# Probability-buffer recycling and schedule draining before the attention-output transpose in a hand-scheduled transformer layer

A Trainium2 kernel in raw Bass, reviewed for correctness before it was run.

## The reference

~~~python
import numpy as np
import jax
import jax.numpy as jnp
def _softmax(x, axis=-1):
    return jax.nn.softmax(x, axis=axis)
def _gelu(x):
    return jax.nn.gelu(x, approximate=True)
def _silu(x):
    return jax.nn.silu(x)
def _sigmoid(x):
    return jax.nn.sigmoid(x)
def _layernorm(x, axis=-1, eps=1e-05):
    m = jnp.mean(x, axis=axis, keepdims=True)
    v = jnp.var(x, axis=axis, keepdims=True)
    return (x - m) / jnp.sqrt(v + eps)
def _scatter_add(tgt, idx, src, axis=0):
    return tgt.at[idx].add(src)
def _segment_sum(src, seg, n):
    return jax.ops.segment_sum(src, seg, n)
kernel_name = 'mk_seq_postln_d1_jaxref_r4_7abe9d'
def setup_inputs(seed: int=0):
    np.random.seed(seed)
    _w = jnp.asarray
    def _L0_attn_setup():
        import math
        import jax, jax.numpy as jnp
        import numpy as np
        B, T, D_MODEL, N_HEADS = (2, 512, 256, 16)
        HEAD_DIM = D_MODEL // N_HEADS
        def _alibi_slopes(n_heads: int) -> np.ndarray:
            def pow2(n):
                start = 2.0 ** (-(8.0 / n))
                return [start * start ** i for i in range(n)]
            if math.log2(n_heads).is_integer():
                s = pow2(n_heads)
            else:
                cp = 2 ** math.floor(math.log2(n_heads))
                base = pow2(cp)
                extra = pow2(2 * cp)[1::2]
                s = base + extra[:n_heads - cp]
            return np.asarray(s, dtype=np.float32)
        SLOPES = jnp.asarray(_alibi_slopes(N_HEADS))
        key = jax.random.key(seed)
        k1, k2, k3 = jax.random.split(key, 3)
        x = jax.random.normal(k1, (B, T, D_MODEL), dtype=jnp.float32)
        Wqkv = jax.random.normal(k2, (D_MODEL, 3 * D_MODEL), dtype=jnp.float32) * 0.02
        Wout = jax.random.normal(k3, (D_MODEL, D_MODEL), dtype=jnp.float32) * 0.02
        return {'x': x, 'Wqkv': Wqkv, 'Wout': Wout}
    _L0_attn_in = _L0_attn_setup()
    def _L0_ffn_setup():
        import jax, jax.numpy as jnp
        import numpy as np
        DIM = 256
        HIDDEN = 768
        SCALE = 1.0 / 127.0
        def _dequant(w_int, dtype):
            return w_int.astype(dtype) * jnp.asarray(SCALE, dtype)
        key = jax.random.key(seed)
        k_x, k_g, k_u, k_d = jax.random.split(key, 4)
        x = jax.random.normal(k_x, (4, 512, DIM), dtype=jnp.float32)
        w_gate = jax.random.randint(k_g, (HIDDEN, DIM), -127, 128, dtype=jnp.int32)
        w_up = jax.random.randint(k_u, (HIDDEN, DIM), -127, 128, dtype=jnp.int32)
        w_down = jax.random.randint(k_d, (DIM, HIDDEN), -127, 128, dtype=jnp.int32)
        return {'x': x, 'w_gate': w_gate, 'w_up': w_up, 'w_down': w_down}
    _L0_ffn_in = _L0_ffn_setup()
    _d = {'L0_attn_x': _L0_attn_in['x'], 'L0_attn_Wqkv': _L0_attn_in['Wqkv'], 'L0_attn_Wout': _L0_attn_in['Wout'], 'L0_ffn_w_gate': _L0_ffn_in['w_gate'], 'L0_ffn_w_up': _L0_ffn_in['w_up'], 'L0_ffn_w_down': _L0_ffn_in['w_down']}
    _x0 = _d['L0_attn_x']
    _d['L0_attn_x'] = jax.random.normal(jax.random.fold_in(jax.random.key(seed), 1), (32, 512, 256), dtype=_x0.dtype)
    del _x0
    return _d
def reference(L0_attn_x, L0_attn_Wqkv, L0_attn_Wout, L0_ffn_w_gate, L0_ffn_w_up, L0_ffn_w_down):
    def _L0_attn_ref(x, Wqkv, Wout):
        import math
        import jax, jax.numpy as jnp
        import numpy as np
        B, T, D_MODEL, N_HEADS = (2, 512, 256, 16)
        HEAD_DIM = D_MODEL // N_HEADS
        def _alibi_slopes(n_heads: int) -> np.ndarray:
            def pow2(n):
                start = 2.0 ** (-(8.0 / n))
                return [start * start ** i for i in range(n)]
            if math.log2(n_heads).is_integer():
                s = pow2(n_heads)
            else:
                cp = 2 ** math.floor(math.log2(n_heads))
                base = pow2(cp)
                extra = pow2(2 * cp)[1::2]
                s = base + extra[:n_heads - cp]
            return np.asarray(s, dtype=np.float32)
        SLOPES = jnp.asarray(_alibi_slopes(N_HEADS))
        Bc, Tc, Dc = x.shape
        qkv = x @ Wqkv
        q, k, v = jnp.split(qkv, 3, axis=-1)
        q = q.reshape(Bc, Tc, N_HEADS, HEAD_DIM)
        k = k.reshape(Bc, Tc, N_HEADS, HEAD_DIM)
        v = v.reshape(Bc, Tc, N_HEADS, HEAD_DIM)
        scale = 1.0 / math.sqrt(HEAD_DIM)
        logits = jnp.einsum('bihd,bjhd->bhij', q, k) * scale
        pos = jnp.arange(Tc, dtype=jnp.float32)
        rel = pos[None, :] - pos[:, None]
        logits = logits + SLOPES[None, :, None, None] * rel[None, None, :, :]
        causal = pos[:, None] >= pos[None, :]
        logits = jnp.where(causal[None, None, :, :], logits, -jnp.inf)
        attn = jax.nn.softmax(logits, axis=-1)
        out = jnp.einsum('bhij,bjhd->bihd', attn, v).reshape(Bc, Tc, Dc)
        return out @ Wout
    def _L0_ffn_ref(x, w_gate, w_up, w_down):
        import jax, jax.numpy as jnp
        import numpy as np
        DIM = 256
        HIDDEN = 768
        SCALE = 1.0 / 127.0
        def _dequant(w_int, dtype):
            return w_int.astype(dtype) * jnp.asarray(SCALE, dtype)
        wg = _dequant(w_gate, x.dtype)
        wu = _dequant(w_up, x.dtype)
        wd = _dequant(w_down, x.dtype)
        gate = jnp.einsum('bsd,hd->bsh', x, wg)
        up = jnp.einsum('bsd,hd->bsh', x, wu)
        h = jax.nn.silu(gate) * up
        return jnp.einsum('bsh,dh->bsd', h, wd)
    x = L0_attn_x
    x = _layernorm(x + _L0_attn_ref(x, L0_attn_Wqkv, L0_attn_Wout), axis=-1)
    x = _layernorm(x + _L0_ffn_ref(x, L0_ffn_w_gate, L0_ffn_w_up, L0_ffn_w_down), axis=-1)
    return x
_drawn_inputs = setup_inputs
def setup_inputs(seed=0):
    import zlib
    import numpy as np
    out = dict(_drawn_inputs(seed))
    spreads = {}
    factors = {}
    for name, (base, spread) in spreads.items():
        noise = np.random.default_rng([zlib.crc32(name.encode()), seed]).standard_normal(out[name].shape)
        drawn = base * np.exp(spread * noise) if base else spread * noise
        out[name] = jnp.asarray(drawn.astype(out[name].dtype))
    for name, factor in factors.items():
        out[name] = (out[name] * factor).astype(out[name].dtype)
    return out
~~~

## The kernel before

This version produced NaN or inf:

~~~text
NonfiniteError: work_bank1 has 16384 nan elements, 25%
~~~

~~~python
from contextlib import ExitStack
import numpy as np
import concourse.bass as bass
from concourse import mybir
F32 = mybir.dt.float32
F32R = mybir.dt.float32r
BF16 = mybir.dt.bfloat16
I32 = mybir.dt.int32
ALU = mybir.AluOpType
ACT = mybir.ActivationFunctionType
AX = mybir.AxisListType
P = 128
HEADS, HEAD_DIM = 16, 16
UNIT_HEADS = P // HEAD_DIM
GROUP = 4
SPLIT_ROWS = 4 * HEAD_DIM
ALIBI_ROWS = 4
MAX_ROWS = 2
PASS1_ROWS = 96
MAX_ROW = PASS1_ROWS
MIN_COLUMNS = 256
BANK = 512
PV_LAG = 5
LEAD = 3
PER_STEP = (1.45, 1.95)
MASKED = -3.0e38
EPS = 1e-5
W_SCALE = float(np.float32(1.0 / 127.0))
class Sem:
    def __init__(self, handle):
        self.handle, self.count = handle, 0
class Queue:
    def __init__(self):
        self.steps, self.reached = [], {}
    def wait(self, *marks):
        for sem, value in marks:
            if self.reached.get(sem, 0) < value:
                self.reached[sem] = value
                self.steps.append(lambda e, s=sem.handle, v=value: e.wait_ge(s, v))
    def put(self, instruction, sem=None, by=1):
        if sem is None:
            self.steps.append(instruction)
            return None
        self.steps.append(lambda e, f=instruction, s=sem.handle, n=by: f(e).then_inc(s, n))
        sem.count += by
        return (sem, sem.count)
    def play(self, engine):
        for step in self.steps:
            step(engine)
def alibi_slopes():
    start = 2.0 ** (-(8.0 / HEADS))
    return np.asarray([start * start ** i for i in range(HEADS)], dtype=np.float32)
def constants(tokens, scale):
    slopes = alibi_slopes() / np.float32(scale)
    slope_hi = (slopes.view(np.uint32) & np.uint32(0xFFFFF000)).view(np.float32)
    slope_lo = slopes - slope_hi
    position = np.arange(tokens, dtype=np.float32) - tokens // 2
    ones = np.ones(tokens, np.float32)
    rows = np.zeros((ALIBI_ROWS + MAX_ROWS, 2, HEADS, tokens), np.float32)
    for h in range(HEADS):
        rows[0, 0, h], rows[0, 1, h] = slope_hi[h] * ones, position
        rows[1, 0, h], rows[1, 1, h] = slope_lo[h] * ones, position
        rows[2, 0, h], rows[2, 1, h] = position, -slope_hi[h] * ones
        rows[3, 0, h], rows[3, 1, h] = position, -slope_lo[h] * ones
        rows[4, 1, h] = rows[5, 1, h] = -ones
    identity = np.eye(P, dtype=np.float32)
    mask = np.where(np.arange(P)[None, :] > np.arange(P)[:, None], np.float32(MASKED), np.float32(0))
    return rows, np.stack([identity, mask.astype(np.float32)], 1)
def build(nc, x, w_qkv, w_out, w_gate, w_up, w_down, edge_rows, squares, out):
    batches, tokens, dim = x.shape
    hidden = w_gate.shape[0]
    blocks = tokens // P
    kd = dim // P
    kh = hidden // P
    scale = HEAD_DIM ** -0.5
    units = batches * 2
    half_tokens = tokens // 2
    assert tokens == BANK and HEADS == 2 * UNIT_HEADS and kd == 2 and blocks == 4
    with ExitStack() as ctx:
        def sb(name, shape, dt=F32):
            return ctx.enter_context(nc.sbuf_tensor(name, shape, dt))
        def ps(name, shape, dt=F32):
            return ctx.enter_context(nc.psum_tensor(name, shape, dt))
        def sem(name):
            return Sem(ctx.enter_context(nc.semaphore(name)))
        wqkv_hi, wqkv_lo = sb("wqkv_hi", [P, kd, 3 * dim], F32R), sb("wqkv_lo", [P, kd, 3 * dim], F32R)
        wout_hi, wout_lo = sb("wout_hi", [P, kd, dim], F32R), sb("wout_lo", [P, kd, dim], F32R)
        wgate_t, wup_t = sb("wgate_t", [P, kd, hidden], F32R), sb("wup_t", [P, kd, hidden], F32R)
        wdown_t = sb("wdown_t", [P, kh, dim], F32R)
        ident = sb("ident", [P, P])
        ident_bf, mask_bf = sb("ident_bf", [P, P], BF16), sb("mask_bf", [P, P], BF16)
        minus_half = sb("minus_half", [P, blocks])
        q_rows = [sb(f"q_rows{i}", [P, UNIT_HEADS, tokens], F32R) for i in range(2)]
        k_rows = [sb(f"k_rows{i}", [P, UNIT_HEADS, tokens], F32R) for i in range(2)]
        staged = {n: sb(f"staged_{n}", [P, tokens], F32R) for n in ("q_hi", "q_lo", "k_hi", "k_lo")}
        v_ones = [sb(f"v_ones{i}", [P, blocks, HEADS, 2 * HEAD_DIM]) for i in range(2)]
        x_sb = sb("x_sb", [P, blocks, dim])
        xt_hi, xt_lo = sb("xt_hi", [P, kd, tokens], F32R), sb("xt_lo", [P, kd, tokens], F32R)
        probs = [sb(f"probs{i}", [P, GROUP, tokens]) for i in range(3)]
        row_max = [sb(f"row_max{i}", [P, blocks, UNIT_HEADS]) for i in range(2)]
        max_hi, max_lo = sb("max_hi", [UNIT_HEADS, tokens], F32R), sb("max_lo", [UNIT_HEADS, tokens], F32R)
        pv_t = [sb(f"pv_t{i}", [P, tokens]) for i in range(2)]
        rden = [sb(f"rden{i}", [P, blocks, GROUP]) for i in range(2)]
        attn = sb("attn", [P, blocks, dim])
        x1 = [sb(f"x1_{i}", [P, blocks, dim]) for i in range(2)]
        x1t_hi, x1t_lo = sb("x1t_hi", [P, kd, tokens], F32R), sb("x1t_lo", [P, kd, tokens], F32R)
        stats1, moments1 = sb("stats1", [P, blocks, 6]), sb("moments1", [P, blocks, 2])
        stats2, moments2 = sb("stats2", [P, 2, 6]), sb("moments2", [P, 2, 2])
        var1, rstd1 = sb("var1", [P, blocks]), sb("rstd1", [P, blocks])
        var2, rstd2 = sb("var2", [P, 2]), sb("rstd2", [P, 2])
        h_full = [sb(f"h_full{i}", [P, half_tokens]) for i in range(2)]
        h_hi, h_lo = sb("h_hi", [P, kh, half_tokens], F32R), sb("h_lo", [P, kh, half_tokens], F32R)
        result = [sb(f"result{i}", [P, 2, dim]) for i in range(2)]
        bounce = nc.dram_tensor("bounce", [2, 4, HEAD_DIM, UNIT_HEADS, tokens], F32, kind="Internal").ap()
        edge_copy = nc.dram_tensor("edge_copy", [ALIBI_ROWS + MAX_ROWS, 2, HEADS, tokens], F32, kind="Internal").ap()
        score_banks = [ps(f"score_bank{i}", [P, BANK]) for i in range(3)]
        max_banks = [ps(f"max_bank{i}", [P, BANK]) for i in range(2)]
        work_banks = [ps(f"work_bank{i}", [P, BANK]) for i in range(2)]
        pv_bank = ps("pv_bank", [P, BANK])
        pe, act, dve, pool, sp = Queue(), Queue(), Queue(), Queue(), Queue()
        s_const, s_weights = sem("s_const"), sem("s_weights")
        s_x, s_residual = sem("s_x"), [sem(f"s_residual{i}") for i in range(2)]
        s_spread = [sem(f"s_spread{i}") for i in range(2)]
        s_bounced = [sem(f"s_bounced{i}") for i in range(2)]
        s_edge = sem("s_edge")
        s_maxrow = [sem(f"s_maxrow{i}") for i in range(2)]
        s_store = [sem(f"s_store{i}") for i in range(2)]
        s_pe_work, s_pe_score, s_pe_pv = (sem(n) for n in ("s_pe_work", "s_pe_score", "s_pe_pv"))
        s_act, s_act_exp, s_dve, s_dve_max, s_pool = (sem(n) for n in ("s_act", "s_act_exp", "s_dve", "s_dve_max", "s_pool"))
        class Ring:
            def __init__(self, banks):
                self.banks, self.free, self.turn = banks, [[] for _ in banks], 0
            def take(self):
                i = self.turn % len(self.banks)
                self.turn += 1
                while self.free[i] is None:
                    pending.pop(0)[1]()
                pe.wait(*self.free[i])
                self.free[i] = None
                def release(*marks_):
                    self.free[i] = list(marks_)
                return release, self.banks[i]
        work, maxima, scores = Ring(work_banks), Ring(max_banks), Ring(score_banks)
        def mm(o, lhs, rhs, start, stop, sem=None, **kw):
            return pe.put(lambda e, o=o, l=lhs, r=rhs: e.matmul(o, l, r, start=start, stop=stop,
                                                                skip_group_check=True, **kw), sem)
        def transpose(o, i, sem=None):
            n = i.shape[0]
            return pe.put(lambda e: e.transpose(o, i, ident[0:n, 0:n]), sem)
        def split_out(release, bank, rows, hi, lo, made, free, then):
            src = bank[0:rows, :]
            act.wait(made, *free)
            hi_done = act.put(lambda e: e.activation(hi, src, ACT.Copy), s_act)
            def low():
                dve.wait(made, hi_done, *free)
                lo_done = dve.put(lambda e: e.tensor_tensor(lo, src, hi.bitcast(F32), ALU.subtract), s_dve)
                release(hi_done, lo_done)
                then(hi_done, lo_done)
            later(1, low)
        pending, clock = [], [0]
        def later(steps, f):
            pending.append((clock[0] + steps, f))
            pending.sort(key=lambda x: x[0])
        def tick():
            clock[0] += 1
            while pending and pending[0][0] <= clock[0]:
                pending.pop(0)[1]()
        def flush():
            while pending:
                pending.pop(0)[1]()
        def flat(buffer, size):
            dims = " ".join("abc"[:len(buffer.shape) - 1])
            return buffer[:].rearrange(f"p {dims} -> p ({dims})")[:, 0:size]
        raw_qkv = flat(probs[0], kd * 3 * dim).rearrange("p (k n) -> p k n", k=kd)
        raw_out = flat(attn, kd * dim).rearrange("p (k n) -> p k n", k=kd)
        gate_f = flat(probs[1], kh * dim).rearrange("p (t n) -> p t n", t=kh)
        up_f = flat(probs[2], kh * dim).rearrange("p (t n) -> p t n", t=kh)
        down_f = flat(v_ones[1], kd * hidden).rearrange("p (t n) -> p t n", t=kd)
        squares_sb = x1[0][:, 0:1, :].rearrange("p a (s n) -> p (a s) n", s=2)
        def load_x(b, target, arrived, *free):
            sp.wait(*free)
            return sp.put(lambda e: e.dma_start(target[:, :, :], x[b].rearrange("(t p) d -> p t d", p=P)), arrived, 16)
        sp.put(lambda e: e.dma_start(squares_sb, squares), s_const, 16)
        const_in = (s_const, s_const.count)
        for rows in q_rows + k_rows:
            zeroed = pool.put(lambda e, rows=rows: e.memset(rows[SPLIT_ROWS:, :, :].bitcast(F32), 0.0), s_pool)
        edges_in = sp.put(lambda e: e.dma_start(edge_copy, edge_rows), s_edge, 16)
        x_in = {0: load_x(0, x_sb, s_x)}
        sp.put(lambda e: e.dma_start(raw_qkv, w_qkv.rearrange("(k p) n -> p k n", p=P)), s_weights, 16)
        sp.put(lambda e: e.dma_start(raw_out, w_out.rearrange("(k p) n -> p k n", p=P)), s_weights, 16)
        sp.put(lambda e: e.dma_start(gate_f.bitcast(I32), w_gate.rearrange("(t p) n -> p t n", p=P)), s_weights, 16)
        sp.put(lambda e: e.dma_start(up_f.bitcast(I32), w_up.rearrange("(t p) n -> p t n", p=P)), s_weights, 16)
        sp.put(lambda e: e.dma_start(down_f.bitcast(I32), w_down.rearrange("(t p) n -> p t n", p=P)), s_weights, 16)
        weights_in = (s_weights, s_weights.count)
        sp.wait(edges_in, zeroed)
        for z in range(2):
            heads = slice(z * UNIT_HEADS, (z + 1) * UNIT_HEADS)
            for rows, row, side, first, n in ((q_rows[z], SPLIT_ROWS, 0, 0, ALIBI_ROWS), (k_rows[z], SPLIT_ROWS, 1, 0, ALIBI_ROWS),
                                              (k_rows[z], MAX_ROW, 1, ALIBI_ROWS, MAX_ROWS)):
                edges_done = sp.put(lambda e, rows=rows, row=row, side=side, first=first, n=n, heads=heads: e.dma_start(
                    rows[row:row + n, :, :].bitcast(F32), edge_copy[first:first + n, side, heads, :]), s_edge, 16)
        dve.wait(const_in)
        dve.put(lambda e: e.tensor_copy(ident[:, :], squares_sb[:, 0, :]), s_dve)
        dve.put(lambda e: e.tensor_copy(ident_bf[:, :], squares_sb[:, 0, :]), s_dve)
        dve.put(lambda e: e.tensor_copy(mask_bf[:, :], squares_sb[:, 1, :]), s_dve)
        dve.put(lambda e: e.memset(minus_half[:, :], -0.5), s_dve)
        ident_done = dve.put(lambda e: e.memset(v_ones[0][:, :, :, HEAD_DIM:], 1.0), s_dve)
        dve.wait(weights_in)
        hi = dve.put(lambda e: e.tensor_copy(wqkv_hi[:, :, :], raw_qkv), s_dve)
        hi2 = dve.put(lambda e: e.tensor_copy(wout_hi[:, :, :], raw_out), s_dve)
        dve.put(lambda e: e.tensor_copy(gate_f, gate_f.bitcast(I32)), s_dve)
        dve.put(lambda e: e.tensor_copy(up_f, up_f.bitcast(I32)), s_dve)
        as_float = dve.put(lambda e: e.tensor_copy(down_f, down_f.bitcast(I32)), s_dve)
        dve.wait(hi, hi2)
        dve.put(lambda e: e.tensor_tensor(wqkv_lo[:, :, :], raw_qkv, wqkv_hi[:, :, :].bitcast(F32), ALU.subtract), s_dve)
        wqkv_done = dve.put(lambda e: e.tensor_tensor(wout_lo[:, :, :], raw_out, wout_hi[:, :, :].bitcast(F32), ALU.subtract), s_dve)
        dve.wait(as_float)
        x1_done, residual_in = {}, {}
        ffn_weights_done, v_ones_done = [], []
        marks = {}
        def got(*keys):
            return [m for k in keys for m in (marks[k] if isinstance(marks[k], list) else [marks[k]])]
        def maybe(*keys):
            return [m for k in keys if k in marks for m in (marks[k] if isinstance(marks[k], list) else [marks[k]])]
        def transposed(src, dst_hi, dst_lo, ready, free, key):
            for c in range(kd):
                release, bank = work.take()
                pe.wait(*ready)
                for t in range(blocks):
                    made = transpose(bank[:, t * P:(t + 1) * P], src[:, t, c * P:(c + 1) * P],
                                     s_pe_work if t == blocks - 1 else None)
                marks[(key + "_read_src",)] = made
                def out_(release=release, bank=bank, c=c, made=made):
                    split_out(release, bank, P, dst_hi[:, c, :], dst_lo[:, c, :], made, free,
                              lambda a, d: marks.update({(key, c): [a, d]}))
                later(1, out_)
                yield
        def project(hf, u):
            for name, col in (("q", hf * P), ("k", dim + hf * P)):
                release, bank = work.take()
                pe.wait(*got(("xt", 0), ("xt", 1)), wqkv_done)
                terms = [(w, xx) for w, xx in ((wqkv_hi, xt_hi), (wqkv_hi, xt_lo), (wqkv_lo, xt_hi))]
                n = 0
                for w, xx in terms:
                    for c in range(kd):
                        made = mm(bank[:, :], w[:, c, col:col + P], xx[:, c, :], n == 0, n == 5,
                                  s_pe_work if n == 5 else None)
                        n += 1
                marks[("xt_read",)] = made
                def out_(release=release, bank=bank, name=name, made=made):
                    split_out(release, bank, P, staged[name + "_hi"][:, :], staged[name + "_lo"][:, :], made,
                              maybe(("staged_read", u - 1)), lambda a, d: marks.update({("staged", name): [a, d]}))
                later(1, out_)
                yield
        def values(b):
            for t0 in range(0, blocks, 2):
                release, bank = work.take()
                pe.wait(*got(("xt", 0), ("xt", 1)), wqkv_done)
                for t in range(2):
                    n = 0
                    for w, xx in ((wqkv_hi, xt_hi), (wqkv_lo, xt_hi), (wqkv_hi, xt_lo)):
                        for c in range(kd):
                            made = mm(bank[:, t * dim:(t + 1) * dim], xx[:, c, (t0 + t) * P:(t0 + t + 1) * P],
                                      w[:, c, 2 * dim:3 * dim], n == 0, n == 5, s_pe_work if (t, n) == (1, 5) else None)
                            n += 1
                marks[("xt_read",)] = made
                def out_(release=release, bank=bank, t0=t0, made=made):
                    act.wait(made, *maybe(("pv_done", 2 * b - 3)))
                    done = act.put(lambda e: e.activation(v_ones[b % 2][:, t0:t0 + 2, :, 0:HEAD_DIM],
                                                          bank[:, :].rearrange("p (t h d) -> p t h d", t=2, d=HEAD_DIM),
                                                          ACT.Copy), s_act)
                    release(done)
                    marks[("v", b, t0)] = done
                later(1, out_)
                yield
        def spread(u):
            z = u % 2
            names = ("q_hi", "q_lo", "k_hi", "k_lo")
            sp.wait(*got(("staged", "q"), ("staged", "k")), *maybe(("spread", u - 2)))
            for n, name in enumerate(names):
                last = sp.put(lambda e, n=n, name=name: e.dma_start(
                    bounce[z, n].rearrange("d h t -> h d t"), staged[name][:, :].bitcast(F32)), s_bounced[z], 16)
            marks[("staged_read", u)] = last
        def gather(u):
            z = u % 2
            sp.wait(edges_done, *got(("staged_read", u)), *maybe(("scores2", u - 2)))
            for rows, r0, n0, n in ((q_rows[z], 0, 0, 2), (q_rows[z], 2, 0, 2), (k_rows[z], 0, 2, 2),
                                    (k_rows[z], 2, 3, 1), (k_rows[z], 3, 2, 1)):
                last = sp.put(lambda e, rows=rows, r0=r0, n0=n0, n=n: e.dma_start(
                    rows[r0 * HEAD_DIM:(r0 + n) * HEAD_DIM, :, :].bitcast(F32),
                    bounce[z, n0:n0 + n].rearrange("n d h t -> (n d) h t")), s_spread[z], 16)
            marks[("spread", u)] = last
        def scores_max(u):
            q, k, m = q_rows[u % 2], k_rows[u % 2], row_max[u % 2]
            for h0 in range(0, UNIT_HEADS, GROUP):
                for qb in range(blocks):
                    n = (qb + 1) * P
                    width = max(n, MIN_COLUMNS)
                    heads = BANK // width
                    for h in range(h0, h0 + GROUP, heads):
                        release, bank = maxima.take()
                        pe.wait(*got(("spread", u)), ident_done)
                        for g in range(heads):
                            c0 = g * width
                            mm(bank[:, c0:c0 + width], q[0:PASS1_ROWS, h + g, qb * P:(qb + 1) * P],
                               k[0:PASS1_ROWS, h + g, 0:width], True, False)
                            made = mm(bank[:, c0 + n - P:c0 + n], ident_bf[:, :], mask_bf[:, :], False, True,
                                      s_pe_work if g == heads - 1 else None)
                        def out_(release=release, bank=bank, h=h, n=n, width=width, heads=heads, qb=qb, made=made):
                            dve.wait(made, *maybe(("max_read", u - 2)))
                            done = dve.put(lambda e: e.tensor_reduce(
                                m[:, qb, h:h + heads], bank[:, 0:heads * width].rearrange("p (h n) -> p h n", n=width)[:, :, 0:n],
                                AX.X, ALU.max), s_dve_max)
                            release(done)
                            marks[("max", u)] = done
                        later(1, out_)
                        yield
        def max_rows(u):
            flush()
            release, bank = work.take()
            pe.wait(*got(("max", u)))
            for qb in range(blocks):
                made = transpose(bank[0:UNIT_HEADS, qb * P:(qb + 1) * P], row_max[u % 2][:, qb, :],
                                 s_pe_work if qb == blocks - 1 else None)
            marks[("max_read", u)] = made
            both = []
            split_out(release, bank, UNIT_HEADS, max_hi[:, :], max_lo[:, :], made, maybe(("maxrow", u - 1)),
                      lambda a, d: both.extend([a, d]))
            flush()
            sp.wait(*both, *maybe(("scores2", u - 2)))
            for r, src in enumerate((max_hi, max_lo)):
                last = sp.put(lambda e, r=r, src=src: e.dma_start(
                    q_rows[u % 2][MAX_ROW + r:MAX_ROW + r + 1, :, :].bitcast(F32), src[:, :].bitcast(F32)),
                    s_maxrow[u % 2], 16)
            marks[("maxrow", u)] = last
            yield
        probs_free, probs_next = [[wqkv_done], None, None], [0]
        def attend(u):
            b, hf = u // 2, u % 2
            q, k, v = q_rows[hf], k_rows[hf], v_ones[b % 2]
            for g in range(UNIT_HEADS // GROUP):
                for j in range(blocks):
                    n = tokens - j * P
                    width = max(n, MIN_COLUMNS)
                    skip = width - n
                    heads = BANK // width
                    slot = probs_next[0] % 3
                    probs_next[0] += 1
                    state = {"exps": None}
                    free = ffn_weights_done if probs_free[slot] is None else list(probs_free[slot])
                    for h in range(0, GROUP, heads):
                        release, bank = scores.take()
                        pe.wait(*got(("maxrow", u)))
                        for e_ in range(heads):
                            hh = g * GROUP + h + e_
                            c0 = e_ * width
                            mm(bank[:, c0:c0 + width], k[:, hh, j * P:(j + 1) * P],
                               q[:, hh, tokens - width:tokens], True, False)
                            made = mm(bank[:, c0 + skip:c0 + skip + P], mask_bf[:, :], ident_bf[:, :], False, True,
                                      s_pe_score if e_ == heads - 1 else None)
                        marks[("scores2", u)] = made
                        def exp_(release=release, bank=bank, h=h, n=n, width=width, skip=skip, heads=heads, slot=slot, made=made, free=free, state=state):
                            act.wait(made, *free)
                            done = act.put(lambda e: e.activation(
                                probs[slot][:, h:h + heads, 0:n], bank[:, 0:heads * width].rearrange("p (h n) -> p h n", n=width)[:, :, skip:],
                                ACT.Exp, scale=scale), s_act_exp)
                            release(done)
                            state["exps"] = done
                        later(1, exp_)
                        yield
                    def pv_(g=g, j=j, n=n, slot=slot, state=state):
                        pe.wait(state["exps"], *got(("v", b, (j // 2) * 2)), *v_ones_done)
                        if j == 0:
                            pe.wait(*maybe(("pv_bank_free",)))
                        for h in range(GROUP):
                            done = mm(pv_bank[32 * h:32 * h + 32, j * P:tokens], v[:, j, hf * UNIT_HEADS + g * GROUP + h, :],
                                      probs[slot][:, h, 0:n], j == 0, j == blocks - 1,
                                      s_pe_pv if h == GROUP - 1 else None, tile_position=(0, 32 * h))
                        probs_free[slot] = [done]
                        marks[("pv_done", u)] = done
                    later(PV_LAG, pv_)
                def normalise(g=g):
                    z = g % 2
                    act.wait(*got(("pv_done", u)), *maybe(("pv_t_read", z)))
                    copied = act.put(lambda e: e.activation(pv_t[z][:, :], pv_bank[:, :], ACT.Copy), s_act)
                    marks[("pv_bank_free",)] = copied
                    later(3, lambda: divide(g, z, copied))
                def divide(g, z, copied):
                    release, bank = work.take()
                    pe.wait(copied)
                    for t in range(blocks):
                        made = transpose(bank[:, t * P:(t + 1) * P], pv_t[z][:, t * P:(t + 1) * P],
                                         s_pe_work if t == blocks - 1 else None)
                    marks[("pv_t_read", z)] = made
                    later(1, lambda: divide_out(g, z, release, bank, made))
                def divide_out(g, z, release, bank, made):
                    both = bank[:, :].rearrange("p (t h c) -> p t h c", t=blocks, c=2 * HEAD_DIM)
                    dve.wait(made, *maybe(("rden_read", z)))
                    inverse = dve.put(lambda e: e.reciprocal(rden[z][:, :, :], both[:, :, :, HEAD_DIM]), s_dve)
                    dve.wait(inverse, *maybe(("attn_read",)))
                    c0 = (hf * UNIT_HEADS + g * GROUP) * HEAD_DIM
                    r = rden[z][:, :, :]
                    wide = bass.AP(tensor=r.tensor, offset=r.offset, ap=[list(a) for a in r.ap] + [[0, HEAD_DIM]])
                    o = attn[:, :, c0:c0 + GROUP * HEAD_DIM].rearrange("p t (h d) -> p t h d", d=HEAD_DIM)
                    last = None
                    for t in range(blocks):
                        last = dve.put(lambda e, t=t: e.tensor_tensor(o[:, t], both[:, t, :, 0:HEAD_DIM], wide[:, t], ALU.mult), s_dve)
                    marks[("rden_read", z)] = last
                    release(inverse, last)
                    marks[("attn", b)] = last
                later(PV_LAG + 3, normalise)
        def project_out(b):
            for t0 in range(0, blocks, 2):
                release, bank = work.take()
                pe.wait(*got(("attn_t", 0), ("attn_t", 1)), wqkv_done)
                for t in range(2):
                    n = 0
                    for w, a in ((wout_hi, xt_hi), (wout_lo, xt_hi), (wout_hi, xt_lo)):
                        for c in range(kd):
                            made = mm(bank[:, t * dim:(t + 1) * dim], a[:, c, (t0 + t) * P:(t0 + t + 1) * P],
                                      w[:, c, :], n == 0, n == 5, s_pe_work if (t, n) == (1, 5) else None)
                            n += 1
                marks[("attn_t_read",)] = made
                def out_(release=release, bank=bank, t0=t0, made=made):
                    dve.wait(made, residual_in[b])
                    added = dve.put(lambda e: e.tensor_tensor(
                        x1[b % 2][:, t0:t0 + 2, :], bank[:, :].rearrange("p (t d) -> p t d", t=2),
                        x1[b % 2][:, t0:t0 + 2, :], ALU.add), s_dve)
                    release(added)
                    dve.wait(added)
                    for t in range(t0, t0 + 2):
                        stat = dve.put(lambda e, t=t: e.bn_stats(stats1[:, t, :], x1[b % 2][:, t, :]), s_dve)
                    dve.wait(stat)
                    for t in range(t0, t0 + 2):
                        agg = dve.put(lambda e, t=t: e.bn_aggr(moments1[:, t, :], stats1[:, t, :]), s_dve)
                    marks[("moments1",)] = agg
                later(1, out_)
                yield
            flush()
            dve.wait(*got(("moments1",)))
            vdone = dve.put(lambda e: e.tensor_scalar(var1[:, :], moments1[:, :, 1], EPS, None, ALU.add), s_dve)
            pool.wait(vdone)
            rdone = pool.put(lambda e: e.tensor_tensor(rstd1[:, :], var1[:, :], minus_half[:, :], ALU.pow), s_pool)
            yield
            dve.wait(rdone)
            for t in range(blocks):
                done = dve.put(lambda e, t=t: e.tensor_scalar(x1[b % 2][:, t, :], x1[b % 2][:, t, :], moments1[:, t, 0:1],
                                                              rstd1[:, t:t + 1], ALU.subtract, ALU.mult), s_dve)
            marks[("x1", b)] = x1_done[b] = done
            yield
        def ffn(b, part):
            t0 = part * 2
            cols = slice(part * half_tokens, (part + 1) * half_tokens)
            split = {}
            for m in range(kh):
                release, bank = work.take()
                pe.wait(*got(("x1t", 0), ("x1t", 1)), *ffn_weights_done)
                for g, w in enumerate((wgate_t, wup_t)):
                    n = 0
                    for xx in (x1t_hi, x1t_lo):
                        for c in range(kd):
                            made = mm(bank[:, g * half_tokens:(g + 1) * half_tokens], w[:, c, m * P:(m + 1) * P],
                                      xx[:, c, cols], n == 0, n == 3, s_pe_work if (g, n) == (1, 3) else None)
                            n += 1
                marks[("x1t_read",)] = made
                z = m % 2
                gate, up = bank[:, 0:half_tokens], bank[:, half_tokens:2 * half_tokens]
                def tanh_(z=z, gate=gate, made=made, m=m):
                    act.wait(made, *maybe(("h_split", z)))
                    marks[("tanh",)] = act.put(lambda e: e.activation(h_full[z][:, :], gate, ACT.Tanh, scale=0.5 * W_SCALE), s_act)
                def silu_(z=z, gate=gate, up=up, made=made, release=release):
                    dve.wait(made, marks[("tanh",)])
                    s_done = dve.put(lambda e: e.scalar_tensor_tensor(h_full[z][:, :], h_full[z][:, :], 1.0, gate,
                                                                      ALU.add, ALU.mult), s_dve)
                    dve.wait(s_done)
                    h_done = dve.put(lambda e: e.scalar_tensor_tensor(h_full[z][:, :], h_full[z][:, :], 0.5 * W_SCALE * W_SCALE,
                                                                      up, ALU.mult, ALU.mult), s_dve)
                    release(marks[("tanh",)], s_done, h_done)
                    marks[("h",)] = h_done
                def split_(z=z, m=m):
                    pool.wait(marks[("h",)], *maybe(("down_read",)))
                    hi_done = pool.put(lambda e: e.tensor_copy(h_hi[:, m, :], h_full[z][:, :]), s_pool)
                    pool.wait(hi_done)
                    lo_done = pool.put(lambda e: e.tensor_tensor(h_lo[:, m, :], h_full[z][:, :],
                                                                 h_hi[:, m, :].bitcast(F32), ALU.subtract), s_pool)
                    marks[("h_split", z)] = [lo_done]
                    split[m] = lo_done
                later(1, tanh_)
                later(2, silu_)
                later(3, split_)
                yield
            for _ in range(2):
                yield
            while kh - 1 not in split:
                pending.pop(0)[1]()
            release, bank = work.take()
            for m in range(kh):
                pe.wait(split[m], *ffn_weights_done)
                for n, hh in enumerate((h_hi, h_lo)):
                    for t in range(2):
                        down_done = mm(bank[:, t * dim:(t + 1) * dim], hh[:, m, t * P:(t + 1) * P], wdown_t[:, m, :],
                                       (m, n, t) == (0, 0, 0), m == kh - 1,
                                       s_pe_work if (m, n, t) == (kh - 1, 1, 1) else None)
            marks[("down_read",)] = down_done
            yield
            z = part
            dve.wait(down_done, x1_done[b], *maybe(("stored", z)))
            added = dve.put(lambda e: e.scalar_tensor_tensor(result[z][:, :, :], bank[:, :].rearrange("p (t d) -> p t d", t=2), W_SCALE,
                                                             x1[b % 2][:, t0:t0 + 2, :], ALU.mult, ALU.add), s_dve)
            release(added)
            marks[("x1_read", b)] = added
            dve.wait(added)
            for t in range(2):
                stat = dve.put(lambda e, t=t: e.bn_stats(stats2[:, t, :], result[z][:, t, :]), s_dve)
            dve.wait(stat)
            for t in range(2):
                agg = dve.put(lambda e, t=t: e.bn_aggr(moments2[:, t, :], stats2[:, t, :]), s_dve)
            dve.wait(agg)
            vdone = dve.put(lambda e: e.tensor_scalar(var2[:, :], moments2[:, :, 1], EPS, None, ALU.add), s_dve)
            pool.wait(vdone)
            rdone = pool.put(lambda e: e.tensor_tensor(rstd2[:, :], var2[:, :], minus_half[:, 0:2], ALU.pow), s_pool)
            yield
            yield
            dve.wait(rdone)
            for t in range(2):
                done = dve.put(lambda e, t=t: e.tensor_scalar(result[z][:, t, :], result[z][:, t, :], moments2[:, t, 0:1],
                                                              rstd2[:, t:t + 1], ALU.subtract, ALU.mult), s_dve)
            sp.wait(done)
            marks[("stored", z)] = sp.put(lambda e: e.dma_start(
                out[b, t0 * P:(t0 + 2) * P, :].rearrange("(t p) d -> p t d", p=P), result[z][:, :, :]), s_store[z], 16)
            yield
        def weave(a, b, ratio):
            for _ in a:
                yield
                for _ in range(ratio):
                    if next(b, "end") != "end":
                        yield
            yield from b
        def others(w):
            if 0 <= w < units:
                gather(w)
            if w % 2 == 0 and 0 <= (w - 2) // 2 < batches:
                n = (w - 2) // 2
                residual_in[n] = load_x(n, x1[n % 2], s_residual[n % 2], *maybe(("x1_read", n - 2)))
            b = (w - 3) // 2
            if w % 2 == 1 and 0 <= b < batches:
                yield from transposed(attn, xt_hi, xt_lo, got(("attn", b)), maybe(("xt_read",)), "attn_t")
                marks[("attn_read",)] = marks[("attn_t_read_src",)]
                flush()
                yield from project_out(b)
            if w % 2 == 1 and (w + 1) // 2 < batches:
                n = (w + 1) // 2
                yield from transposed(x_sb, xt_hi, xt_lo, [x_in[n], ident_done],
                                      maybe(("xt_read",), ("attn_t_read",)), "xt")
                if n + 1 < batches:
                    x_in[n + 1] = load_x(n + 1, x_sb, s_x, *got(("xt_read_src",)))
                flush()
                yield from values(n)
            if 0 <= w + 1 < units:
                yield from project((w + 1) % 2, w + 1)
                flush()
                spread(w + 1)
            if w == 0:
                yield from ffn_weights()
            part = (w - 4) // 2
            yield from weave(ffn(part, w % 2) if 0 <= part < batches else iter(()),
                             scores_max(w) if 0 <= w < units else iter(()), 3)
            if w % 2 == 1 and 0 <= b < batches:
                yield from transposed(x1[b % 2], x1t_hi, x1t_lo, got(("x1", b)), maybe(("x1t_read",)), "x1t")
            if 0 <= w < units:
                yield from max_rows(w)
            flush()
        def ffn_weights():
            pe.wait(ident_done, as_float)
            for src, dst, tiles, parts in ((gate_f, wgate_t, kd, kh), (up_f, wup_t, kd, kh), (down_f, wdown_t, kh, kd)):
                for c in range(tiles):
                    for r0 in range(0, parts, 4):
                        n = min(4, parts - r0)
                        release, bank = work.take()
                        for r in range(n):
                            made = transpose(bank[:, r * P:(r + 1) * P], src[:, r0 + r, c * P:(c + 1) * P],
                                             s_pe_work if r == n - 1 else None)
                        act.wait(made)
                        done = act.put(lambda e, d=dst, c=c, r0=r0, n=n, bank=bank:
                                       e.activation(d[:, c, r0 * P:(r0 + n) * P], bank[:, 0:n * P], ACT.Copy), s_act)
                        release(done)
                        yield
            ffn_weights_done.append(done)
            dve.wait(done)
            v_ones_done.append(dve.put(lambda e: e.memset(v_ones[1][:, :, :, HEAD_DIM:], 1.0), s_dve))
        for w in range(-1, units + 5):
            fill = others(w)
            for _ in range(LEAD):
                next(fill, None)
                tick()
            debt = 0.0
            for _ in attend(w - 1) if 0 <= w - 1 < units else ():
                tick()
                debt += PER_STEP[w % 2]
                while debt >= 1:
                    debt -= 1
                    if next(fill, "end") != "end":
                        tick()
            for _ in fill:
                tick()
        flush()
        for z in range(2):
            sp.wait(marks[("stored", z)])
        block = ctx.enter_context(nc.Block())
        @block.sync
        def _(e):
            sp.play(e)
        @block.tensor
        def _(e):
            pe.play(e)
        @block.scalar
        def _(e):
            act.play(e)
        @block.vector
        def _(e):
            dve.play(e)
        @block.gpsimd
        def _(e):
            pool.play(e)
_INS = ["L0_attn_x", "L0_attn_Wqkv", "L0_attn_Wout", "L0_ffn_w_gate", "L0_ffn_w_up", "L0_ffn_w_down"]
def kernel(**inputs):
    import concourse.bacc as _bacc
    from concourse.bass_utils import run_bass_kernel_spmd as _run
    nc = _bacc.Bacc("TRN2", target_bir_lowering=False, num_devices=1)
    arrays, args = {}, []
    tables = constants(inputs["L0_attn_x"].shape[1], HEAD_DIM ** -0.5)
    named = [(n, np.ascontiguousarray(inputs[n])) for n in _INS] + list(zip(("edge_rows", "squares"), tables))
    for name, a in named:
        arrays[name] = a
        args.append(nc.dram_tensor(name, a.shape, mybir.dt.from_np(a.dtype), kind="ExternalInput").ap())
    out = nc.dram_tensor("out", inputs["L0_attn_x"].shape, F32, kind="ExternalOutput").ap()
    build(nc, *args, out)
    return _run(nc, [arrays], core_ids=[0]).results[0]["out"]
~~~

## The change

The kernel emits five engine queues in one global order and delays evacuation steps through a `pending` list. The change makes each of the three `probs` buffers carry an explicit in-use state, so a new set of exponentials waits for the PV matmuls that last read that buffer, which are emitted early if they are still queued. It also drains the delayed steps at the start of every odd window, so all normalised head outputs of a batch are emitted before `attn` is transposed for the output projection.

~~~diff
--- before.py
+++ after.py
@@ -333,9 +333,9 @@
                     q_rows[u % 2][MAX_ROW + r:MAX_ROW + r + 1, :, :].bitcast(F32), src[:, :].bitcast(F32)),
                     s_maxrow[u % 2], 16)
             marks[("maxrow", u)] = last
             yield
-        probs_free, probs_next = [[wqkv_done], None, None], [0]
+        probs_free, probs_next = [[wqkv_done], ffn_weights_done, ffn_weights_done], [0]
         def attend(u):
             b, hf = u // 2, u % 2
             q, k, v = q_rows[hf], k_rows[hf], v_ones[b % 2]
             for g in range(UNIT_HEADS // GROUP):
@@ -346,9 +346,11 @@
                     heads = BANK // width
                     slot = probs_next[0] % 3
                     probs_next[0] += 1
                     state = {"exps": None}
-                    free = ffn_weights_done if probs_free[slot] is None else list(probs_free[slot])
+                    while probs_free[slot] is None:
+                        pending.pop(0)[1]()
+                    free, probs_free[slot] = probs_free[slot], None
                     for h in range(0, GROUP, heads):
                         release, bank = scores.take()
                         pe.wait(*got(("maxrow", u)))
                         for e_ in range(heads):
@@ -542,8 +544,10 @@
             if w % 2 == 0 and 0 <= (w - 2) // 2 < batches:
                 n = (w - 2) // 2
                 residual_in[n] = load_x(n, x1[n % 2], s_residual[n % 2], *maybe(("x1_read", n - 2)))
             b = (w - 3) // 2
+            if w % 2 == 1:
+                flush()
             if w % 2 == 1 and 0 <= b < batches:
                 yield from transposed(attn, xt_hi, xt_lo, got(("attn", b)), maybe(("xt_read",)), "attn_t")
                 marks[("attn_read",)] = marks[("attn_t_read_src",)]
                 flush()
~~~

## The check

The check is the build for the chip, then a run in the instruction-level simulator with its race detector on. The run must end, and the outputs must be finite and agree with the reference within bounds. The ways it can end:

A. it passes
B. a data race: two accesses to the same memory (SBUF, PSUM or DRAM) that nothing orders, a PSUM bank conflict among them
C. a semaphore race: a wait that different increments can meet, or an increment or clear that is not ordered with a wait and can change what the wait sees
D. deadlock or hang: instructions wait on each other for ever, whether the build finds the cycle, the simulator stops, or the run times out
E. NaN or inf turns up in an output or on the way
F. wrong values: finite, but they differ from the reference by more than the check allows
G. a read of memory that was never written or still holds another tile's data, or an access out of bounds
H. the build refuses the kernel: no space, an operand or instruction that the hardware rules do not allow, or a check of the builder such as low-precision accumulation
I. the chip stops the program with an error

## The review, before the run

**The earlier NaN.** 16384 elements of a [128, 512] bank is 64 partitions by 256 columns. That matches the `c == 1` transpose of `attn` with head group g=1 (64 columns) unwritten in blocks t=2,3. Blocks 0 and 1 held finite `raw_out` data. The last `divide_out` of the batch had not been emitted when `transposed(attn, ...)` was.

The chain after the last group is `later(PV_LAG + 3, normalise)`, then 3 ticks, then 1. That is 12 ticks, and a window with its fill exhausted gives only the LEAD ticks. The new `flush()` pops until `pending` is empty, so the whole chain is emitted. `got(("attn", b))` is evaluated afterwards and names the final DVE write.

**`attn` reuse.** `marks[("attn_read",)]` is set on the third `next(fill)`, inside LEAD=3 and before any `attend` step of the next batch. `divide_out` waits on it. Safe.

**`probs` slots.**
- A slot is set to None when taken and set to `[done]` by its `pv_`.
- `pv_` is queued before the slot comes round again three j-steps later, so the `while` loop always finds it in `pending`.
- At a group boundary without fill, the reuse gap is 2+2=4 ticks against PV_LAG=5. The old code could read a stale mark there, for example in window 64; this one cannot.
- First uses of slots 1 and 2 wait on `ffn_weights_done`, filled in window 0, before `attend(0)` in window 1. Slot 0 waits on `wqkv_done`.

**Order inside `pending`.** Pops follow due time with a stable sort. `normalise` is due at c+8. The next group's first `pv_` is due no earlier than c+4+5=c+9, so `pv_bank_free` is always current. In the FFN, `silu_` of m precedes `tanh_` of m+1, and `split_` of m precedes `tanh_` of m+2, even at one tick per step.

**Work ring.** Every release sits in `pending` or is inline, except the down-projection bank, which is held across one yield. By then `scores_max` is spent (24 steps at ratio 3 give 8 rounds; the down yield is the ninth). At most one `divide` fits, and it takes the other bank. No pop from an empty list. The new flush runs when no generator holds a bank.

**Deadlock.** Every wait names a mark already emitted, so the global emission order is acyclic.

**`xt` reuse.** In window 65 the `attn` transpose passes only `("xt_read",)`, although `project_out(30)` read `xt` last. `split_out` also waits `made`, a later count on `s_pe_work`, which covers that read. Safe.

**Other buffers.**
- `v_ones`: `values(b)` waits `pv_done` of unit 2b-3, final after the flush.
- `q_rows`/`k_rows`: `gather(u)` and `max_rows(u)` wait `scores2` of u-2.
- `x1`: the reload at window 2n+2 waits `x1_read` of n-2, set last in window 2n+1.
- `staged`, `bounce`, `max_hi`, `pv_t`, `rden`, `h_hi` and `result` each have a read mark that is emitted in time.
- DMA semaphores: each next batch of increments is issued only after the previous full count was consumed. Counts stay below about 3000.

**PSUM.** The down projection starts only at (0,0,0). The Trainium skill's PSUM page says a start clears the whole bank's bits on the quadrants the matmul writes, here all four, and unset columns are overwritten, so t=1 begins cleanly. DVE instructions take at most one PSUM input. GpSimd touches none.

**Numerics.** Hi/lo splits cover the QK product with all four terms. SiLU as 0.5·g·(1+tanh(g/2)) carries the W_SCALE factors correctly. `bn_aggr` variance is intended to match the reference's biased one.

**Least trusted.** The code after the `attn` transpose of window 3 (`project_out`, the GpSimd `pow`, the FFN) lies downstream of the earlier failure. Next is the reliance on latest-value keys such as `("tanh",)` and `("h",)`. The tick arithmetic above closes these.

Chances: A 76%, B 8%, C 2%, D 2%, E 4%, F 5%, G 1%, H 1%, I 1%.

Forecast: A

## The result

The version passed the check.

## Why

**The attention transpose.** The earlier run gives the clearest evidence: `work_bank1` held 16384 NaN elements, 25% of a [128, 512] bank. In window 2 the fill has 27 steps (2 from `project`, 24 from `scores_max`, 1 from `max_rows`). LEAD uses 3 of them. The 24 `attend` steps at 1.45 could draw 34, so the fill runs out early and its closing `flush()` is over before the last group queues `later(PV_LAG + 3, normalise)`. No tick follows. Window 3 then evaluated `got(("attn", b))` with the mark of the previous group.

Columns 192 to 255 of `attn` were still unwritten, except in blocks 0 and 1, which had held `raw_out`. That leaves 64 partitions by 256 columns, exactly 16384. The bank number fits too. The work ring had been taken 36 times: 6, 17, 7 and 3 in windows -1 to 2, plus three divides. So `c == 0` got bank 0 and `c == 1` got bank 1.

After the change, `if w % 2 == 1:` / `flush()` empties `pending`, including callbacks queued by other callbacks, before `transposed(attn, ...)` is called. `got(("attn", b))` therefore names the final DVE write. A flush placed after that call would come too late for the argument, which would already hold the old mark.

**The probability slots.** `free, probs_free[slot] = probs_free[slot], None` marks a slot as in use, and only its `pv_` sets `[done]`. `while probs_free[slot] is None` emits the reader before the exponentials that overwrite it. With no fill, the slot of j=1 is wanted 4 ticks after its `pv_` is queued, against PV_LAG=5. Without the `None`, the exponentials would wait on the previous reader's mark and could overwrite data that PV still needs (not seen in a run). `exp_` is due after 1 tick, so `state["exps"]` is set before `pv_` is popped.

**The accumulation bank.** `normalise` is due at c+8 and the next group's first `pv_` at c+9 at the earliest. Early pops keep due order, so `pv_bank_free` is current. A lag of `PV_LAG + 5` would put `normalise` at c+10, and the next group could restart `pv_bank` before the copy (not run).

**The work ring.** `self.free[i] = None` and the closures' `release` stop a bank from being handed out early. The down projection holds one bank across a yield. `scores_max` is finished by then, and the `normalise` steps that lead to divides are queued at least 12 ticks apart, so at most one other take falls there. An empty `pending` in `take()` would have raised `IndexError` while the queues were being built; the pass shows that it did not.

**Deadlock.** The queues are filled in one global order, and every wait uses a mark already returned by `put`. A missing key in `got` would fail in Python.

**What is not settled.** Neither edit was run alone. The NaN implicates the missing drain. The slot change closes a gap found by counting, for example in window 64, which the earlier NaN gives no information about. The pass states no error margin.

## On a chip

The Trainium skill's PSUM page says that two engines in one bank and quadrant at the same time raise an error on the chip. The ring's release marks, and `pv_done` and `pv_bank_free` for `pv_bank`, are meant to order those accesses, but nothing shown is a hardware run. The chip's float32r rounding and the accuracy of GpSimd `pow` are also left open, since nothing shown measures them.

## The review in hindsight

The review was right. The deciding step was turning 16384 elements into 64 partitions by 256 columns, and from that naming the `divide_out` that had not been emitted. It then checked that the new `flush()` empties `pending` before `got(("attn", b))` is evaluated. Checking the early pops against due order, and that `pv_` is in `pending` when its slot comes round, closed the new `while` loop as well.

One detail is loose: "a window with its fill exhausted gives only the LEAD ticks". The wait is computed at the first `next(fill)` of window 3, before any LEAD tick, so the chain had zero ticks, not three. The conclusion does not change. Counting the ring's takes would also have accounted for the name `work_bank1`, which the review left unexplained.

## What to carry to other kernels

When waits are built from "latest mark" dictionaries, check that the producer has been emitted by the time the mark is looked up, above all where a filler schedule can run dry. For a buffer recycled after a fixed delay, count the shortest reuse gap against that delay, or mark the buffer as in use and force its reader out first; in either case the new write must still be ordered after that read, for example by a wait on that reader's mark or on a later one that covers that read. The size of a NaN region can point to the missing write: here 25% of a bank fitted one head group in two token blocks.
